# A change to a kernel

A Trainium2 kernel in raw Bass. Each change is traced through the code before it is run; then its result is given, and at the end why.

## The inputs

From the reference program:

~~~python
kernel_name = 'mk_decoder_preln_d1_seqx_r4_6592c0'
~~~

The reference program's inputs, by name, type and shape:

~~~text
x: float32 [32, 100, 256]
ctx_1024: float32 [32, 361, 256]
mask_Bx1x1xS2_if1: int32 [32, 1, 1, 361]
L0_attn_wq: float32 [1024, 256]
L0_attn_wk: float32 [1024, 256]
L0_attn_wv: float32 [1024, 256]
L0_attn_wo: float32 [256, 1024]
L0_xattn_Wq: float32 [256, 256]
L0_xattn_bq: float32 [256]
L0_xattn_Wk: float32 [256, 256]
L0_xattn_bk: float32 [256]
L0_xattn_Wv: float32 [256, 256]
L0_xattn_bv: float32 [256]
L0_xattn_Wo: float32 [256, 256]
L0_xattn_bo: float32 [256]
L0_ffn_centroids: float32 [8, 256]
L0_ffn_w1: float32 [8, 256, 1024]
L0_ffn_b1: float32 [8, 1024]
L0_ffn_w2: float32 [8, 1024, 256]
L0_ffn_b2: float32 [8, 256]
L0_ffn_gamma: float32 [8, 256]
L0_ffn_beta: float32 [8, 256]
~~~

## The kernel

This version passes the check below. Parts that the changes do not touch are left out, as marked.

~~~python
from contextlib import ExitStack
import concourse.bass as bass
from concourse import mybir
F32 = mybir.dt.float32
F32R = mybir.dt.float32r
I32 = mybir.dt.int32
U32 = mybir.dt.uint32
ALU = mybir.AluOpType
ACT = mybir.ActivationFunctionType
AX_X = mybir.AxisListType.X
B, S, D = 32, 100, 256
KD = D // 128
EPS = 1e-5
H1, HD1 = 16, 64
O1 = H1 * HD1
QUAD = 4
QUADS = B // QUAD
QT_TOK = QUAD * S
GH = 4
GB = H1 // GH
GQ = QUAD * GB
ROWS = S * O1 // HD1
NT = O1 // 128
S2 = 361
S2E = S2 + 1
H2, HD2 = 16, 16
KT = [121, 121, 119]
KT0 = [0, 121, 242]
HG = 8
NEG = -1.0e30
E, F = 8, 1024
NF = F // 128
T = 256
TILES = (B * S + E * (T - 1)) // T
SLOTS = TILES * T
ROWW = D + 1
NO_TOKEN = 100000.0
def split3(pe, out, hi_l, lo_l, hi_r, lo_r, first, last):
    pe.matmul(out, hi_l, lo_r, start=first, stop=False)
    pe.matmul(out, lo_l, hi_r, start=False, stop=False)
    return pe.matmul(out, hi_l, hi_r, start=False, stop=last)
def constants(nc, c):
    with nc.semaphore("pool_step") as pool_step, nc.Block() as block:
        @block.gpsimd
        def _(pool):
            pool.memset(c.empty[:, 0:D], 0.0).then_inc(pool_step, 1)
            pool.memset(c.empty[:, D:ROWW], NO_TOKEN).then_inc(pool_step, 1)
            pool.memset(c.ident[:], 0.0).then_inc(pool_step, 1)
            pool.memset(c.neg_ident[:], 0.0).then_inc(pool_step, 1)
            pool.memset(c.minus_half[:], -0.5).then_inc(pool_step, 1)
            pool.memset(c.ones_f[:], 1.0).then_inc(pool_step, 1)
            pool.memset(c.before[:], 1.0).then_inc(pool_step, 1)
            pool.memset(c.head_of_8[:], 1.0).then_inc(pool_step, 1)
            pool.wait_ge(pool_step, 8)
            pool.affine_select(out=c.ident[:], in_=c.ident[:], compare_op=ALU.not_equal, fill=1.0, base=0,
                               pattern=[[-1, 128]], channel_multiplier=1).then_inc(pool_step, 1)
            pool.affine_select(out=c.neg_ident[:], in_=c.neg_ident[:], compare_op=ALU.not_equal, fill=-1.0, base=0,
                               pattern=[[-1, 128]], channel_multiplier=1).then_inc(pool_step, 1)
            pool.affine_select(out=c.before[:], in_=c.before[:], compare_op=ALU.is_gt, fill=0.0, base=0,
                               pattern=[[1, S]], channel_multiplier=-1).then_inc(pool_step, 1)
            pool.affine_select(out=c.head_of_8[:], in_=c.head_of_8[:], compare_op=ALU.is_ge, fill=0.0, base=0,
                               pattern=[[-HD2, HG]], channel_multiplier=1).then_inc(pool_step, 1)
            pool.wait_ge(pool_step, 12)
            pool.affine_select(out=c.head_of_8[:], in_=c.head_of_8[:], compare_op=ALU.is_ge, fill=0.0, base=HD2 - 1,
                               pattern=[[HD2, HG]], channel_multiplier=-1).then_inc(pool_step, 1)
            pool.wait_ge(pool_step, 13)
            pool.tensor_tensor(c.head_of[:], c.head_of_8[:, 0:4], c.head_of_8[:, 4:8], ALU.add).then_inc(pool_step, 1)
        @block.vector
        def _(dve):
            dve.wait_ge(pool_step, 8)
            dve.tensor_copy(c.ones_r[:], c.ones_f[:])
class Shared:
    pass
def reach(eng, semaphore, value):
    if isinstance(value, int) and value <= 0:
        return
    eng.wait_ge(semaphore, value)
def at_batch(tensor, b, cols):
    if isinstance(b, int):
        return tensor[:, b, cols]
    return tensor[:, bass.ds(b, 1), cols].rearrange("p b d -> p (b d)")
def self_attention(nc, c, x, wqkT, wvT, woT, v_dram, xs):
    with ExitStack() as ctx:
        def sb(name, shape, dt=F32):
            return ctx.enter_context(nc.sbuf_tensor(name, shape, dt))
        def psum(name, shape, dt=F32):
            return ctx.enter_context(nc.psum_tensor(name, shape, dt))
        def sem(name):
            return ctx.enter_context(nc.semaphore(name))
        PAD = 256 - 2 * S
        w_stage = sb("w_stage", [128, 2, KD, O1])
        w_hi = sb("w_hi", [128, 4, KD, O1], F32R)
        w_lo = sb("w_lo", [128, 4, KD, O1], F32R)
        stats = sb("stats", [S, QUAD, 6])
        mv = sb("mv", [S, QUAD, 2])
        var_eps = sb("var_eps", [S, QUAD])
        rstd = sb("rstd", [S, QUAD])
        xn = sb("xn", [S, QUAD, D])
        x_hi = sb("x_hi", [128, KD, QT_TOK], F32R)
        x_lo = sb("x_lo", [128, KD, QT_TOK], F32R)
        q_t = sb("q_t", [128, 2, ROWS])
        k_t = sb("k_t", [128, 2, ROWS])
        v_tok = sb("v_tok", [S, 2, O1])
        v_ext = sb("v_ext", [S, QUAD, H1, HD1 + 1])
        q_hi = sb("q_hi1", [128, 2, GH * S], F32R)
        k_pair = sb("k_pair", [128, 2, GH * 2 * S + PAD], F32R)
        row_max = sb("row_max", [S, 2, 2, GH])
        diag = sb("diag", [S, 2, GH, S], F32R)
        probs = sb("probs", [S, 2, GH * S])
        recip = sb("recip", [S, 2, GH])
        o_norm = sb("o_norm", [S, 2, GH * HD1])
        o_hi = sb("o_hi", [128, 2, ROWS // 2], F32R)
        o_lo = sb("o_lo", [128, 2, ROWS // 2], F32R)
        ps_p = [psum(f"ps_p{i}", [128, 512]) for i in range(2)]
        ps_s = [psum(f"ps_s{i}", [128, 512]) for i in range(2)]
        ps_t = [psum(f"ps_t{i}", [128, 512]) for i in range(2)]
        ps_o = [psum("ps_o", [128, 512]), ps_p[1]]
        ps_ot = psum("ps_ot", [128, 512])
        ps_y = [ps_p[0], ps_ot]
        dve_passed = sem("dve_passed_a")
        pool_passed = sem("pool_passed_a")
        x_first = sem("x_first")
        x_loaded = sem("x_loaded")
        w_loaded = [sem(f"w_loaded{i}") for i in range(4)]
        w_hi_ready = sem("w_hi_ready")
        w_lo_ready = sem("w_lo_ready")
        ones_ready = sem("ones_ready")
        stats_ready = sem("stats_ready")
        mv_ready = sem("mv_ready")
        eps_added = sem("eps_added")
        rstd_ready = sem("rstd_ready")
        xn_ready = sem("xn_ready")
        filled = sem("filled")
        drained_act = sem("drained_act")
        drained_dve = sem("drained_dve")
        v_stored = [sem(f"v_stored{i}") for i in range(QUAD)]
        v_loaded = [sem(f"v_loaded{i}") for i in range(QUAD)]
        pairs_cleared = sem("pairs_cleared")
        q_hi_ready = sem("q_hi_ready")
        k_pair_act = sem("k_pair_act")
        k_pair_dve = sem("k_pair_dve")
        scores_ready = sem("scores_ready")
        max_ready = sem("max_ready")
        diag_ready = sem("diag_ready")
        shifted_ready = sem("shifted_ready")
        probs_ready = sem("probs_ready")
        pv_ready = sem("pv_ready")
        recip_ready = sem("recip_ready")
        o_ready = sem("o_ready")
        ot_ready = sem("ot_ready")
        ot_copied_act = sem("ot_copied_act")
        ot_copied_dve = sem("ot_copied_dve")
        y_ready = sem("y_ready")
        x1_ready = sem("x1_ready")
        FQ, FV = KD, KD + 2 * NT
        FILLS = FV + 2 * QUAD
        def pair_keys(copy, r, a):
            rows = slice(64 * a, 64 * a + 64)
            out = k_pair[rows, r % 2, 0:GH * 2 * S].rearrange("p (h g j) -> p h g j", h=GH, g=2)[:, :, a, :]
            src = k_t[rows, r // GB, GH * S * (r % GB):GH * S * (r % GB + 1)]
            return copy(out, src.rearrange("p (h j) -> p h j", h=GH))
        def bank(f):
            return ps_s[f] if f < KD else ps_t[f % 2] if f < FQ + 2 else ps_p[f % 2]
        def values_in(r):
            return range(FV, FV + 4) if r < 0 else range(FV + 4 + 2 * r, FV + 6 + 2 * r) if r < 2 else ()
        ROUNDS = GQ // 2
        AHEAD = {ROUNDS + 1: (FQ, FQ + 1), ROUNDS + 2: (FQ + 2, FQ + 3)}
        TAIL = 3
        def batch_of(g):
            return 2 * (g // (2 * GB)) + g % 2
        def quarter_of(g):
            return g % (2 * GB) // 2
        def in_round(r):
            return (2 * r, 2 * r + 1) if 0 <= r < ROUNDS else ()
        def last_round_of_pair(r):
            return 0 <= r < ROUNDS and r % GB == GB - 1
        def spread(copy, f, a):
            t, dst = (f - FQ) // 2, (q_t if (f - FQ) % 2 == 0 else k_t)
            src = bank(f)[64 * a:64 * a + 64, 0:QT_TOK].rearrange("p (i s) -> p i s", s=S)
            for odd in range(2):
                out = dst[64 * odd:64 * odd + 64, :, :].rearrange("p i (s c) -> p i s c", c=H1)[:, :, :, 2 * t + a]
                ins = copy(out, src[:, odd::2, :])
            return ins
        def turned_part(g, a, odd):
            src = ps_ot[64 * a:64 * a + 64, 0:4 * S].rearrange("p (g w k two) -> p g w k two", g=2, w=2, two=2)
            base = quarter_of(g) * GH * S // 2
            hi, lo = (t[64 * odd:64 * odd + 64, :, base:base + GH * S // 2].rearrange(
                "p g (w a k) -> p g w a k", w=2, a=2)[:, :, :, a, :] for t in (o_hi, o_lo))
            return src[:, :, :, :, odd], hi, lo
        block = ctx.enter_context(nc.Block())
        @block.sync
        def _(sp):
            for q in range(QUADS):
                sp.dma_start(c.x[:, QUAD * q:QUAD * (q + 1), 0:D],
                             x[QUAD * q:QUAD * (q + 1)].rearrange("b s d -> s b d")
                             ).then_inc(x_loaded if q else x_first, 16)
            sp.wait_ge(x_loaded, 16 * (QUADS - 1))
            sp.dma_start(xs.rearrange("(k p) d -> p k d", p=128),
                         c.empty[:].unsqueeze(1).to_broadcast([128, SLOTS // 128, ROWW])).then_inc(c.xs_cleared, 16)
            with sp.Fori(0, QUADS) as q:
                for pair in (0, 2):
                    for i in (pair, pair + 1):
                        sp.wait_ge(drained_act, q * FILLS + (FV + 2 * i + 2))
                        sp.wait_ge(drained_dve, q * FILLS + (FV + 2 * i + 2))
                        sp.dma_start(v_dram[bass.ds(q * QUAD + i, 1)].rearrange("b s n -> s (b n)"),
                                     v_tok[:, i % 2, :]).then_inc(v_stored[i], 16)
                    for i in (pair, pair + 1):
                        sp.wait_ge(v_stored[i], q * 16 + 16)
                        sp.dma_start(v_ext[:, i, :, 0:HD1],
                                     v_dram[bass.ds(q * QUAD + i, 1)].rearrange(
                                         "b s n -> (b s n)").rearrange(
                                         "(h j d) -> j h d", j=S, d=HD1)).then_inc(v_loaded[i], 16)
        @block.scalar
        def _(act):
            for i, w in enumerate((wqkT[:, 0:O1], wqkT[:, O1:2 * O1], wvT, woT)):
                if i >= 2:
                    act.wait_ge(w_lo_ready, i - 1)
                act.dma_start(w_stage[:, i % 2].rearrange("p k n -> p (k n)").rearrange(
                    "p (k n) -> p k n", n=w.shape[1]), w.rearrange("(k p) n -> p k n", p=128)
                              ).then_inc(w_loaded[i], 16)
                if i >= 1:
                    act.wait_ge(w_loaded[i - 1], 16)
                    act.copy(w_hi[:, i - 1], w_stage[:, (i - 1) % 2]).then_inc(w_hi_ready, 1)
            act.wait_ge(pairs_cleared, 1)
            act.wait_ge(w_loaded[3], 16)
            act.copy(w_hi[:, 3], w_stage[:, 1]).then_inc(w_hi_ready, 1)
            def leading_bits(q):
                for k in range(KD):
                    act.wait_ge(filled, q * FILLS + (k + 1))
                    act.copy(x_hi[:, k], bank(k)[:, 0:QT_TOK]).then_inc(drained_act, 1)
            def heads_out(q, f):
                act.wait_ge(filled, q * FILLS + (f + 1))
                spread(act.copy, f, 0).then_inc(drained_act, 1)
            def round_operands(q, r):
                if r >= 2:
                    act.wait_ge(scores_ready, q * GQ + 2 * (r - 1))
                pair_keys(act.copy, r, 0).then_inc(k_pair_act, 1)
                act.copy(q_hi[:, r % 2], q_t[:, r // GB, GH * S * (r % GB):GH * S * (r % GB + 1)]
                         ).then_inc(q_hi_ready, 1)
# ... lines 240 to 283 left out
            def inverse_root(q):
                pool.wait_ge(mv_ready, q * QUAD + QUAD)
                pool.sem_inc(pool_passed, 1)
                pool.tensor_scalar(var_eps[:], mv[:, :, 1], EPS, None, ALU.add).then_inc(eps_added, 1)
                pool.wait_ge(eps_added, q + 1)
                pool.tensor_tensor(rstd[:], var_eps[:], c.minus_half[0:S, 0:QUAD], ALU.pow).then_inc(rstd_ready, 1)
# ... lines 290 to 306 left out
            def add_stats(q, i):
                dve.bn_stats(stats[:, i], at_batch(c.x, q * QUAD + i, slice(0, D))).then_inc(stats_ready, 1)
            def moments(q):
                dve.wait_ge(stats_ready, q * QUAD + QUAD)
                dve.sem_inc(dve_passed, 1)
                for i in range(QUAD):
                    dve.bn_aggr(mv[:, i], stats[:, i]).then_inc(mv_ready, 1)
            def low_bits(i):
                dve.wait_ge(w_hi_ready, i + 1)
                dve.tensor_tensor(w_lo[:, i], w_stage[:, i % 2], w_hi[:, i].bitcast(F32),
                                  ALU.subtract).then_inc(w_lo_ready, 1)
# ... lines 318 to 322 left out
            def normalize(q, i):
                dve.wait_ge(rstd_ready, q + 1)
                dve.tensor_scalar(xn[:, i], at_batch(c.x, q * QUAD + i, slice(0, D)), mv[:, i, 0:1],
                                  rstd[:, i:i + 1], ALU.subtract, ALU.mult).then_inc(xn_ready, 1)
# ... lines 327 to 333 left out
            def trailing_bits(q):
                for k in range(KD):
                    dve.wait_ge(drained_act, q * FILLS + (k + 1))
                    dve.tensor_tensor(x_lo[:, k], bank(k)[:, 0:QT_TOK], x_hi[:, k].bitcast(F32),
                                      ALU.subtract).then_inc(drained_dve, 1)
            def heads_out(q, f):
                dve.wait_ge(filled, q * FILLS + (f + 1))
                spread(dve.tensor_copy, f, 1).then_inc(drained_dve, 1)
# ... lines 342 to 410 left out
            def turn_x(q):
                pe.wait_ge(xn_ready, q * QUAD + QUAD)
                for k in range(KD):
                    for i in range(QUAD):
                        ins = pe.transpose(bank(k)[:, S * i:S * (i + 1)], xn[:, i, 128 * k:128 * (k + 1)],
                                           c.ident[0:S, 0:S])
                    ins.then_inc(filled, 1)
# ... lines 418 to 443 left out
                def head(src, g, h):
                    i = batch_of(g)
                    lo, r = 64 * (i % 2), (quarter_of(g) * GH + h) * S
                    return src[lo:lo + 64, i // 2, r:r + S]
# ... lines 448 to 536 left out
def row(b):
    return b if isinstance(b, int) else bass.ds(b, 1)
def cross_attention(nc, c, ctxT, mask, maskT, kb_dram, kd, qd, wq, wk, wv, wo, bq, bk, bv, bo):
    with ExitStack() as ctx:
        def sb(name, shape, dt=F32):
            return ctx.enter_context(nc.sbuf_tensor(name, shape, dt))
        def psum(name, shape, dt=F32):
            return ctx.enter_context(nc.psum_tensor(name, shape, dt))
        def sem(name):
            return ctx.enter_context(nc.semaphore(name))
        KP = KT[0]
# ... lines 548 to 644 left out
        FILLS = 9
        PACKS = 5
        def fill_of(b, f):
            if f == MT1:
                return b
            return b + 1 if f in (MT0, V0, V1, V2) else b + 2
        def exists(b, f):
            return not isinstance(b, int) or 0 <= fill_of(b, f) < B
        def bank(p, f):
            return ps_p[(FILLS * p + f) % 2]
# ... lines 655 to 666 left out
        def bank_free(pe, b, f):
            f -= 2
            if f < 0:
                b, f = b - 1, f + FILLS
            while isinstance(b, int) and b >= -2 and not exists(b, f):
                f -= 2
                if f < 0:
                    b, f = b - 1, f + FILLS
            if not isinstance(b, int) or b >= -2:
                emptied(pe, b, f)
        def more(b, ahead):
            return not isinstance(b, int) or b + ahead < B
# ... lines 679 to 687 left out
            def context(b, p):
                reach(sp, c_lo_ready, b - 1)
                src = ctxT[row(b)].rearrange("o (k p) s -> p (o k) s", p=128) if not isinstance(b, int) else (
                    ctxT[b].rearrange("(k p) s -> p k s", p=128))
                sp.dma_start(c_t[:, p], src).then_inc(ctx_loaded[p], 16)
# ... lines 693 to 736 left out
            def step(b, p):
                if more(b, 4):
                    context(b + 4, p)
                if more(b, 2):
                    store(b + 2, p)
                    pack(b + 2, p, 0)
                    pack(b + 2, p, 1)
# ... lines 744 to 774 left out
            def split_context(b, p):
                pool.wait_ge(ctx_loaded[p], (b - p) * 8 + 16)
                reach(pool, v_filled, (b - 2) * 3 + 3)
                reach(pool, k_filled, (b - 2) * 2 + 2)
                pool.sem_inc(pool_passed, 1)
                pool.tensor_copy(c_hi[:, p, :, 0:S2], c_t[:, p]).then_inc(c_hi_ready, 1)
                pool.wait_ge(c_hi_ready, b + 1)
                pool.tensor_tensor(c_lo[:, p, :, 0:S2], c_t[:, p], c_hi[:, p, :, 0:S2].bitcast(F32),
                                   ALU.subtract).then_inc(c_lo_ready, 1)
            def inverse_root(b):
                pool.wait_ge(mv_ready, b + 1)
                pool.sem_inc(pool_passed, 1)
                pool.tensor_scalar(var_eps[:], mv[:, 1:2], EPS, None, ALU.add).then_inc(eps_added, 1)
                pool.wait_ge(eps_added, b + 1)
                pool.tensor_tensor(rstd[:], var_eps[:], c.minus_half[0:S, 0:1], ALU.pow).then_inc(rstd_ready, 1)
            def add_output_bias(b):
                pool.wait_ge(xn_ready, b + 1)
                pool.sem_inc(pool_passed, 1)
                xb = at_batch(c.x, b, slice(0, D))
                pool.tensor_tensor(xb, xb, bo_sb[:], ALU.add).then_inc(bo_added, 1)
            def live(b, p):
                reach(pool, pv_ready, (b - 2) * 4 + 4)
                pool.sem_inc(pool_passed, 1)
                col = key_live[:, :, b:b + 1] if isinstance(b, int) else key_live[:, :, bass.ds(b, 1)]
                pool.tensor_copy(v_ext[:, p, :, :, HD2:HD2 + 1].rearrange("p k h o -> p k (h o)"),
                                 col.to_broadcast([KP, 3, H2])).then_inc(live_ready, 1)
# ... lines 801 to 808 left out
            def step(b, p):
                if more(b, 3):
                    inverse_root(b + 3)
                if more(b, 1):
                    live(b + 1, 1 - p)
                    add_output_bias(b + 1)
                if more(b, 3):
                    split_context(b + 3, 1 - p)
# ... lines 817 to 822 left out
            def x_turned(b, pp):
                act.wait_ge(xt_filled, b + 1)
                reach(act, q_filled, b)
                act.copy(x_t[:], bank(pp, XT)[:, 0:KD * S]).then_inc(xt_copied, 1)
            def queries(b, pp):
                act.wait_ge(q_filled, b + 1)
                reach(act, q_stored, (b - 1) * 64)
                for g in range(KD):
                    ins = act.activation(q_st[:, pp, 0, g], bank(pp, Q0)[:, S * g:S * (g + 1)], ACT.Identity,
                                         bias=bq_sb[:, g:g + 1])
                ins.then_inc(q_hi_ready, 1)
            def keys(b, pp, g):
                act.wait_ge(k_filled, b * 2 + (g + 1))
                reach(act, k_stored, (b - 1) * 16)
                act.activation(k_st[:, pp, 0, g], bank(pp, K0 + g)[:, 0:S2E], ACT.Identity,
                               bias=bk_sb[:, g:g + 1]).then_inc(k_hi_ready, 1)
            def values(b, pp, kt):
                f = (V0, V1, V2)[kt]
                act.wait_ge(v_filled, b * 3 + (kt + 1))
                if kt == 0:
                    reach(act, pv_ready, (b - 2) * 4 + 4)
                n = KT[kt]
                act.copy(v_ext[0:n, pp, kt, :, 0:HD2],
                         bank(1 - pp, f)[0:n, 0:D].rearrange("p (h d) -> p h d", h=H2)).then_inc(v_copied, 1)
            def maxima(b, p, half):
                f, it = (MT0, 1 - p) if half == 0 else (MT1, p)
                act.wait_ge(mt_filled, b * 2 + (half + 1))
                reach(act, max_placed[half], b * 16)
                act.activation(neg_max[:, half], bank(it, f)[0:HG, 0:S], ACT.Copy, scale=-1.0).then_inc(mt_copied, 1)
                act.wait_ge(mt_copied, b * 2 + (half + 1))
                reach(act, shifted_ready, (b - 2) * 12 + (6 * half + 6))
                act.dma_start(q2[97:98, p, 2 * half:2 * half + 2].rearrange("p u g (a s) -> p (u g a) s", a=2).bitcast(F32),
                              neg_max[:, half].unsqueeze(1).bitcast(F32)).then_inc(max_placed[half], 16)
            def exps(b, u, kt):
                if kt == 0:
                    reach(act, pv_ready, b * 4 + (u - 1))
                i = 3 * u + kt
                act.wait_ge(shifted_ready, b * 12 + (i + 1))
                act.sem_inc(act_passed, 1)
                act.activation(probs[0:KT[kt], u % 2, kt], ps_t[i % 2][0:KT[kt], 0:4 * S], ACT.Exp,
                               scale=HD2 ** -0.5).then_inc(probs_ready, 1)
            def raw_out(b):
                act.wait_ge(pv_ready, b * 4 + 4)
                reach(act, raw_turned, b)
                act.copy(o_raw[:], ps_o[:, 0:4 * S]).then_inc(raw_copied, 1)
            def turned_out(b):
                act.wait_ge(ot_ready, b + 1)
                reach(act, y_ready, b)
                for k in range(KD):
                    ins = act.activation(o_t[:, S * k:S * (k + 1)], ps_f[:, S * k:S * (k + 1)], ACT.Identity,
                                         bias=bv_sb[:, k:k + 1])
                ins.then_inc(ot_copied, 1)
# ... lines 875 to 929 left out
            def norm_stats(b):
                reach(dve, xn_ready, b)
                dve.bn_stats(stats[:], at_batch(c.x, b, slice(0, D))).then_inc(stats_ready, 1)
                dve.wait_ge(stats_ready, b + 1)
                dve.sem_inc(dve_passed, 1)
                dve.bn_aggr(mv[:], stats[:]).then_inc(mv_ready, 1)
            def normalize(b):
                dve.wait_ge(rstd_ready, b + 1)
                reach(dve, xt_filled, b)
                dve.tensor_scalar(xn[:], at_batch(c.x, b, slice(0, D)), mv[:, 0:1], rstd[:], ALU.subtract,
                                  ALU.mult).then_inc(xn_ready, 1)
            def keys(b, pp, g):
                dve.wait_ge(k_hi_ready, b * 2 + (g + 1))
                dve.scalar_tensor_tensor(out=k_st[:, pp, 1, g], in0=bank(pp, K0 + g)[:, 0:S2E],
                                         scalar=bk_sb[:, g:g + 1], in1=k_st[:, pp, 0, g].bitcast(F32),
                                         op0=ALU.add, op1=ALU.subtract).then_inc(k_lo_ready, 1)
            def queries(b, pp):
                dve.wait_ge(q_hi_ready, b + 1)
                for g in range(KD):
                    ins = dve.scalar_tensor_tensor(out=q_st[:, pp, 1, g], in0=bank(pp, Q0)[:, S * g:S * (g + 1)],
                                                   scalar=bq_sb[:, g:g + 1], in1=q_st[:, pp, 0, g].bitcast(F32),
                                                   op0=ALU.add, op1=ALU.subtract)
                ins.then_inc(q_lo_ready, 1)
            def maximum(b, p, h):
                if h % HG == 0:
                    reach(dve, mt_filled, (b - 2) * 2 + (h // HG + 1))
                dve.wait_ge(scores_ready, b * H2 + (h + 1))
                dve.sem_inc(dve_passed, 1)
                dve.reduce_max(row_max[:, p, h:h + 1], ps_s[h % 2][0:S, 0:S2], AX_X).then_inc(max_ready, 1)
            def maxima(b, p, first, end):
                for h in range(first, end):
                    maximum(b, p, h)
            def quotients(b):
                o = ps_f[0:S, 0:H2 * 32].rearrange("p (h d) -> p h d", h=H2)
                dve.wait_ge(raw_turned, b + 1)
                dve.reciprocal(recip[:], o[:, :, HD2]).then_inc(recip_ready, 1)
                dve.wait_ge(recip_ready, b + 1)
                dve.tensor_tensor(o_norm[:].rearrange("p (h d) -> p h d", h=H2), o[:, :, 0:HD2],
                                  recip[:].unsqueeze(2).to_broadcast([S, H2, HD2]), ALU.mult).then_inc(o_ready, 1)
            def residual(b):
                dve.wait_ge(y_ready, b + 1)
                dve.wait_ge(bo_added, b + 1)
                xb = at_batch(c.x, b, slice(0, D))
                dve.tensor_tensor(xb, ps_f[0:S, 0:D], xb, ALU.add).then_inc(x2_ready, 1)
            def route_stats(b):
                dve.wait_ge(x2_ready, b + 1)
                stats = (c.route_stats[:, b] if isinstance(b, int)
                         else c.route_stats[:, bass.ds(b, 1), :].rearrange("p b s -> p (b s)"))
                dve.bn_stats(stats, at_batch(c.x, b, slice(0, D)))
# ... lines 979 to 1040 left out
            def turn_x(b, p):
                bank_free(pe, b, XT)
                pe.wait_ge(xn_ready, fill_of(b, XT) + 1)
                for k in range(KD):
                    ins = pe.transpose(bank(p, XT)[:, S * k:S * (k + 1)], xn[:, 128 * k:128 * (k + 1)],
                                       c.ident[0:S, 0:S])
                ins.then_inc(xt_filled, 1)
            def queries(b, p):
                bank_free(pe, b, Q0)
                pe.wait_ge(xt_copied, fill_of(b, Q0) + 1)
                for g in range(KD):
                    for k in range(KD):
                        ins = pe.matmul(bank(p, Q0)[:, S * g:S * (g + 1)], wq_sb[:, k, 128 * g:128 * (g + 1)],
                                        x_t[:, S * k:S * (k + 1)], start=(k == 0), stop=(k == KD - 1))
                ins.then_inc(q_filled, 1)
            def keys(b, p, g):
                bank_free(pe, b, K0 + g)
                if g == 0:
                    pe.wait_ge(c_lo_ready, fill_of(b, K0) + 1)
                for k in range(KD):
                    cols = slice(128 * g, 128 * (g + 1))
                    ins = split3(pe, bank(p, K0 + g)[:, 0:S2E], wk_hi[:, k, cols], wk_lo[:, k, cols],
                                 c_hi[:, p, k], c_lo[:, p, k], k == 0, k == KD - 1)
                ins.then_inc(k_filled, 1)
            def values(b, p, kt):
                f = (V0, V1, V2)[kt]
                bank_free(pe, b, f)
                rows = slice(KT0[kt], KT0[kt] + KT[kt])
                for k in range(KD):
                    ins = split3(pe, bank(p, f)[0:KT[kt], 0:D], c_hi[:, 1 - p, k, rows], c_lo[:, 1 - p, k, rows],
                                 wv_hi[:, k], wv_lo[:, k], k == 0, k == KD - 1)
                ins.then_inc(v_filled, 1)
            def turn_maxima(b, p, half):
                f = MT1 if half else MT0
                n, par = fill_of(b, f), p if half else 1 - p
                bank_free(pe, b, f)
                pe.wait_ge(max_ready, n * H2 + (HG * half + HG))
                pe.transpose(bank(p, f)[0:HG, 0:S], row_max[:, par, HG * half:HG * (half + 1)],
                             c.ident[0:S, 0:S]).then_inc(mt_filled, 1)
            def scores(b, p, h):
                if h % HG == 0:
                    pe.wait_ge(packed[p][h // HG], (b - p) * (PACKS * 8) + PACKS * 16)
                reach(pe, max_ready, b * H2 + (h - 1))
                u, g, a = h // 4, h // 2 % 2, h % 2
                pe.matmul(ps_s[h % 2][0:S, 0:S2E], q2[0:97, p, u, g, S * a:S * (a + 1)], k2[0:97, p, u, g],
                          start=True, stop=True).then_inc(scores_ready, 1)
# ... lines 1087 to 1108 left out
            def turn_raw(b):
                pe.wait_ge(raw_copied, b + 1)
                reach(pe, x2_ready, b)
                for u in range(4):
                    ins = pe.transpose(ps_f[0:S, 128 * u:128 * (u + 1)], o_raw[:, S * u:S * (u + 1)], c.ident[:])
                ins.then_inc(raw_turned, 1)
            def turn_out(b):
                pe.wait_ge(o_ready, b + 1)
                for k in range(KD):
                    ins = pe.transpose(ps_f[:, S * k:S * (k + 1)], o_norm[:, 128 * k:128 * (k + 1)],
                                       c.ident[0:S, 0:S])
                ins.then_inc(ot_ready, 1)
            def project(b):
                pe.wait_ge(ot_copied, b + 1)
                for k in range(KD):
                    ins = pe.matmul(ps_f[0:S, 0:D], o_t[:, S * k:S * (k + 1)], wo_sb[:, k, :],
                                    start=(k == 0), stop=(k == KD - 1))
                ins.then_inc(y_ready, 1)
# ... lines 1127 to 1145 left out
                def maximum_of(*heads):
                    for h in heads:
                        if nxt:
                            scores(b + 1, 1 - p, h)
# ... lines 1150 to 1209 left out
def over_batches(eng, emit):
    emit(0, 0)
    emit(1, 1)
    with eng.Fori(1, B // 2 - 2) as i:
        emit(i * 2, 0)
        emit(i * 2 + 1, 1)
    for b in range(B - 4, B):
        emit(b, b % 2)
def expert_buffers(nc, c, ctx):
    def sb(name, shape):
        return ctx.enter_context(nc.sbuf_tensor(name, shape, F32))
    c.w1_sb = sb("w1_sb", [128, 2, KD, F])
    c.w2_sb = sb("w2_sb", [128, 2, NF, D])
    c.gam = sb("gam", [128, KD, E])
    c.bet = sb("bet", [128, KD, E])
    c.b1_sb = sb("b1_sb", [128, NF, E])
    c.b2_sb = sb("b2_sb", [128, E, D])
    c.cen = sb("cen", [128, E, D])
    c.tables = ctx.enter_context(nc.semaphore("tables4"))
    c.w_loaded = [ctx.enter_context(nc.semaphore(f"w4_loaded{p}")) for p in range(2)]
def expert_of(eng, c, j):
    return eng.value_load(c.tile_expert[0:1, j:j + 1] if isinstance(j, int)
                          else c.tile_expert[0:1, bass.ds(j, 1)], min_val=0, max_val=E - 1)
def load_weights(sp, c, e, p, w1, w2):
    sp.dma_start(c.w1_sb[:, p], w1[bass.ds(e, 1)].rearrange("o (k p) n -> p (o k) n", p=128)
                 ).then_inc(c.w_loaded[p], 16)
    sp.dma_start(c.w2_sb[:, p], w2[bass.ds(e, 1)].rearrange("o (k p) n -> p (o k) n", p=128)
                 ).then_inc(c.w_loaded[p], 16)
def route(nc, c, centT, xs, w1, w2, gamma, beta, b1, b2, centroids):
    with ExitStack() as ctx:
        def sb(name, shape, dt=F32):
            return ctx.enter_context(nc.sbuf_tensor(name, shape, dt))
        def psum(name, shape, dt=F32):
            return ctx.enter_context(nc.psum_tensor(name, shape, dt))
        def sem(name):
            return ctx.enter_context(nc.semaphore(name))
        MAXT = (B * S + T - 1) // T
# ... lines 1247 to 1330 left out
        def _(act):
            for q in range(QUADS):
                act.wait_ge(turned, q + 1)
                if q >= 2:
                    act.wait_ge(aff_ready, q - 1)
                for k in range(KD):
                    ins = act.copy(f_t[:, q % 2, k], ps_x[2 * (q % 2) + k][:, 0:QT_TOK])
                ins.then_inc(copied, 1)
        @block.tensor
        def _(pe):
            def turn(q):
                pe.wait_ge(feats_ready, q + 1)
                if q >= 2:
                    pe.wait_ge(copied, q - 1)
                for k in range(KD):
                    for i in range(QUAD):
                        ins = pe.transpose(ps_x[2 * (q % 2) + k][:, S * i:S * (i + 1)],
                                           feats[:, q % 2, i, 128 * k:128 * (k + 1)], c.ident[0:S, 0:S])
                ins.then_inc(turned, 1)
            def affinity(q):
                pe.wait_ge(copied, q + 1)
                if q >= 2:
                    pe.wait_ge(aff_copied, q - 1)
                for i in range(QUAD):
                    for k in range(KD):
                        ins = pe.matmul(ps_a[q % 2][0:S, E * i:E * (i + 1)], f_t[:, q % 2, k, S * i:S * (i + 1)],
                                        cent[:, k, :], start=(k == 0), stop=(k == KD - 1))
                ins.then_inc(aff_ready, 1)
# ... lines 1359 to 1372 left out
            def collect(q):
                dve.wait_ge(aff_ready, q + 1)
                dve.tensor_copy(aff[:, QUAD * q:QUAD * (q + 1)],
                                ps_a[q % 2][0:S, 0:QUAD * E].rearrange("p (b e) -> p b e", e=E)).then_inc(aff_copied, 1)
# ... lines 1377 to 1389 left out
            def link(ins):
                n[0] += 1
                ins.then_inc(chain, 1)
                dve.wait_ge(chain, n[0])
            def over_e(t):
                return t.unsqueeze(2).to_broadcast([S, B, E])
            def over_b(t):
                return t.unsqueeze(1).to_broadcast([S, B, E])
# ... lines 1398 to 1408 left out
            while step < B:
                dst = scan[k % 2]
                dve.tensor_copy(dst[:, 0:step], src[:, 0:step])
                link(dve.tensor_tensor(dst[:, step:B], src[:, step:B], src[:, 0:B - step], ALU.add))
                src, step, k = dst, 2 * step, k + 1
            link(dve.tensor_tensor(more[:], src[:, B - 1].unsqueeze(2).to_broadcast([S, E, MAXT]),
                                   steps[:].unsqueeze(1).to_broadcast([S, E, MAXT]), ALU.is_gt))
            link(dve.tensor_reduce(n_tiles[:], more[:], AX_X, ALU.add))
            end, step, j = n_tiles, 1, 0
            while step < E:
                dst = ends[j % 2]
                dve.tensor_copy(dst[:, 0:step], end[:, 0:step])
                link(dve.tensor_tensor(dst[:, step:E], end[:, step:E], end[:, 0:E - step], ALU.add))
                end, step, j = dst, 2 * step, j + 1
            link(dve.tensor_tensor(start[:], end[:], n_tiles[:], ALU.subtract))
            link(dve.tensor_scalar(start[:], start[:], float(T), None, ALU.mult))
            link(dve.tensor_tensor(pos[:], src[:], totals[:], ALU.subtract))
            link(dve.tensor_tensor(pos[:], ps_b[0:S, 0:B * E].rearrange("p (b e) -> p b e", e=E), pos[:], ALU.add))
            link(dve.tensor_tensor(pos[:], pos[:], over_b(start[:]), ALU.add))
            link(dve.tensor_tensor(pos[:], pos[:], onehot[:], ALU.mult))
            link(dve.tensor_reduce(slot_f[:], pos[:], AX_X, ALU.add))
            dve.tensor_copy(slot[:], slot_f[:]).then_inc(slot_ready, 1)
            link(dve.tensor_tensor(past[:], end[0:1].unsqueeze(1).to_broadcast([1, TILES + 1, E]),
                                   tile_no[:].unsqueeze(2).to_broadcast([1, TILES + 1, E]), ALU.is_le))
            link(dve.tensor_reduce(expert_f[:], past[:], AX_X, ALU.add))
            link(dve.tensor_scalar(expert_f[:], expert_f[:], float(E - 1), None, ALU.min))
            dve.tensor_copy(c.tile_expert[:], expert_f[:]).then_inc(experts_ready, 1)
def experts(nc, c, xs, w1, w2, out):
    with ExitStack() as ctx:
        def sb(name, shape, dt=F32):
            return ctx.enter_context(nc.sbuf_tensor(name, shape, dt))
        def psum(name, shape, dt=F32):
            return ctx.enter_context(nc.psum_tensor(name, shape, dt))
        def sem(name):
            return ctx.enter_context(nc.semaphore(name))
        NH = T // 128
        HID_ACT, HID_DVE = (0, 2, 4, 6, 7), (1, 3, 5)
        rows = sb("rows", [128, 2, NH, ROWW])
        stats = sb("stats4", [128, NH, 6])
        mv = sb("mv4", [128, NH, 2])
        var_eps = sb("var_eps4", [128, NH])
        rstd = sb("rstd4", [128, NH])
        feats = sb("feats4", [128, NH, D])
        xhat = sb("xhat", [128, NH, D])
        prod = sb("prod", [128, NH, D])
        z = sb("z", [128, NH])
        ez = sb("ez", [128, NH])
        alpha = sb("alpha", [128, 2, NH])
        xf = sb("xf", [128, 2, NH, D])
        token = sb("token", [128, 2, NH], U32)
        h_in = sb("h_in", [128, 2, KD, T])
        hid = sb("hid", [128, NF, T])
        y = sb("y", [128, NH, D])
        res = sb("res", [128, 2, NH, D])
        ps_x = psum("psd_x", [128, KD * T])
        ps_h = [psum(f"psd_h{i}", [128, 512]) for i in range(4)]
        ps_y = [psum(f"psd_y{i}", [128, 512]) for i in range(NH)]
        act_passed = sem("act_passed4")
        dve_passed = sem("dve_passed4")
        pool_passed = sem("pool_passed4")
        rows_loaded = [sem(f"rows4_loaded{p}") for p in range(2)]
        stats_ready = sem("stats4_ready")
        mv_ready = sem("mv4_ready")
        eps_added = sem("eps4_added")
        rstd_ready = sem("rstd4_ready")
        feats_ready = sem("feats4_ready")
        xhat_ready = sem("xhat_ready")
        prod_ready = sem("prod_ready")
        z_ready = sem("z_ready")
        ez_ready = sem("ez_ready")
        alpha_step = sem("alpha_step")
        xf_ready = sem("xf_ready")
        token_ready = sem("token_ready")
        turned = sem("turned4")
        h_in_ready = sem("h_in_ready")
        hid_filled = sem("hid_filled")
        hid_act = sem("hid_act")
        hid_dve = sem("hid_dve")
        y_filled = sem("y_filled")
        y_ready = sem("y4_ready")
        res_ready = sem("res_ready")
        scattered = [sem(f"scattered{p}") for p in range(2)]
        def over_tiles(eng, emit):
            emit(0, 0, False)
            emit(1, 1, False)
            with eng.Fori(1, TILES // 2 - 1) as i:
                emit(i * 2, 0, False)
                emit(i * 2 + 1, 1, False)
            emit(TILES - 2, 0, False)
            emit(TILES - 1, 1, True)
        block = ctx.enter_context(nc.Block())
        @block.sync
        def _(sp):
            def load_rows(j, p):
                reach(sp, xf_ready, j - 1)
                reach(sp, token_ready, j - 1)
                src = xs[j * T:(j + 1) * T, :] if isinstance(j, int) else xs[bass.ds(j * T, T), :]
                sp.dma_start(rows[:, p], src.rearrange("(t r) d -> r t d", r=128)).then_inc(rows_loaded[p], 16)
            load_rows(0, 0)
            def load(j, p, last):
                if not (isinstance(j, int) and j < 2):
                    e = expert_of(sp, c, j)
                    reach(sp, y_filled, NH * (j - 1))
                    load_weights(sp, c, e, p, w1, w2)
                if not last:
                    load_rows(j + 1, 1 - p)
            over_tiles(sp, load)
        @block.gpsimd
        def _(pool):
            def inverse_root(n):
                pool.wait_ge(mv_ready, n * NH + NH)
                pool.sem_inc(pool_passed, 1)
                pool.tensor_scalar(var_eps[:], mv[:, :, 1], EPS, None, ALU.add).then_inc(eps_added, 1)
                pool.wait_ge(eps_added, n + 1)
                pool.tensor_tensor(rstd[:], var_eps[:], c.minus_half[:, 0:NH], ALU.pow).then_inc(rstd_ready, 1)
            def prepare(j, p):
                inverse_root(j * 2)
                pool.wait_ge(feats_ready, j + 1)
                reach(pool, res_ready, NH * (j - 1))
                pool.tensor_tensor(xf[:, p], rows[:, p, :, 0:D], feats[:], ALU.add).then_inc(xf_ready, 1)
                inverse_root(j * 2 + 1)
            def finish(j, p):
                for t in range(NH):
                    pool.wait_ge(res_ready, NH * j + (t + 1))
                    pool.sem_inc(pool_passed, 1)
                    pool.indirect_dma_start(
                        out=out, out_offset=bass.IndirectOffsetOnAxis(ap=token[:, p, t:t + 1], axis=0),
                        in_=res[:, p, t, :], in_offset=None, bounds_check=B * S - 1,
                        oob_is_err=False).then_inc(scattered[p], 16)
            prepare(0, 0)
            def step(j, p, last):
                if not last:
                    prepare(j + 1, 1 - p)
                finish(j, p)
            over_tiles(pool, step)
            for p in range(2):
                pool.wait_ge(scattered[p], 16 * NH * (TILES // 2))
        @block.scalar
        def _(act):
            act.wait_ge(c.tables, 16 * 5)
            def prepare(j, p):
                e = expert_of(act, c, j)
                act.wait_ge(turned, j + 1)
                act.sem_inc(act_passed, 1)
                for k in range(KD):
                    ins = act.activation(h_in[:, p, k], ps_x[:, T * k:T * (k + 1)], ACT.Identity,
                                         bias=c.bet[:, k, bass.ds(e, 1)], scale=c.gam[:, k, bass.ds(e, 1)])
                ins.then_inc(h_in_ready, 1)
                act.wait_ge(z_ready, j + 1)
                act.activation(ez[:], z[:], ACT.Exp, scale=-1.0).then_inc(ez_ready, 1)
            prepare(0, 0)
            def step(j, p, last):
                e = expert_of(act, c, j)
                for f in HID_ACT:
                    act.wait_ge(hid_filled, NF * j + (f + 1))
                    if f == 0:
                        reach(act, y_filled, NH * j)
                    act.sem_inc(act_passed, 1)
                    act.activation(hid[:, f], ps_h[f % 4][:, 0:T], ACT.Relu,
                                   bias=c.b1_sb[:, f, bass.ds(e, 1)]).then_inc(hid_act, 1)
                if not last:
                    prepare(j + 1, 1 - p)
            over_tiles(act, step)
        @block.vector
        def _(dve):
            dve.wait_ge(c.tables, 16 * 5)
            def moments(n, src):
                for t in range(NH):
                    dve.bn_stats(stats[:, t], src[:, t, 0:D]).then_inc(stats_ready, 1)
                dve.wait_ge(stats_ready, n * NH + NH)
                dve.sem_inc(dve_passed, 1)
                for t in range(NH):
                    dve.bn_aggr(mv[:, t], stats[:, t]).then_inc(mv_ready, 1)
            def normalize(n, dst, src, ready):
                dve.wait_ge(rstd_ready, n + 1)
                for t in range(NH):
                    ins = dve.tensor_scalar(dst[:, t], src[:, t, 0:D], mv[:, t, 0:1], rstd[:, t:t + 1], ALU.subtract,
                                            ALU.mult)
                ins.then_inc(ready, 1)
            def features(j, p):
                dve.wait_ge(rows_loaded[p], (j - p) * 8 + 16)
                reach(dve, xf_ready, j)
                moments(j * 2, rows[:, p])
            def again(j, p):
                normalize(j * 2, feats, rows[:, p], feats_ready)
                dve.wait_ge(feats_ready, j + 1)
                dve.sem_inc(dve_passed, 1)
                moments(j * 2 + 1, feats)
            def center(j, p):
                reach(dve, turned, j)
                normalize(j * 2 + 1, xhat, feats, xhat_ready)
            def weigh(j, p):
                e = expert_of(dve, c, j)
                reach(dve, ez_ready, j)
                dve.tensor_tensor(prod[:], feats[:], c.cen[:, bass.ds(e, 1), :].to_broadcast([128, NH, D]),
                                  ALU.mult).then_inc(prod_ready, 1)
                dve.wait_ge(prod_ready, j + 1)
                dve.tensor_reduce(z[:], prod[:], AX_X, ALU.add).then_inc(z_ready, 1)
                reach(dve, res_ready, NH * (j - 1))
                dve.wait_ge(rows_loaded[p], (j - p) * 8 + 16)
                reach(dve, scattered[p], (j - p) * 16)
                dve.tensor_copy(token[:, p], rows[:, p, :, D]).then_inc(token_ready, 1)
                dve.wait_ge(ez_ready, j + 1)
                dve.tensor_scalar(ez[:], ez[:], 1.0, None, ALU.add).then_inc(alpha_step, 1)
                dve.wait_ge(alpha_step, 2 * j + 1)
                dve.reciprocal(alpha[:, p], ez[:]).then_inc(alpha_step, 1)
            features(0, 0)
            again(0, 0)
            center(0, 0)
            weigh(0, 0)
            def step(j, p, last):
                e = expert_of(dve, c, j)
                for f in HID_DVE:
                    dve.wait_ge(hid_filled, NF * j + (f + 1))
                    if f == 1:
                        reach(dve, y_filled, NH * j)
                    dve.tensor_scalar(hid[:, f], ps_h[f % 4][:, 0:T], c.b1_sb[:, f, bass.ds(e, 1)], 0.0, ALU.add,
                                      ALU.max).then_inc(hid_dve, 1)
                    if f == 1 and not last:
                        features(j + 1, 1 - p)
                if not last:
                    again(j + 1, 1 - p)
                    center(j + 1, 1 - p)
                    weigh(j + 1, 1 - p)
                e = expert_of(dve, c, j)
                dve.wait_ge(alpha_step, 2 * j + 2)
                dve.wait_ge(xf_ready, j + 1)
                reach(dve, scattered[p], (j - p) * 16)
                for t in range(NH):
                    dve.wait_ge(y_filled, NH * j + (t + 1))
                    dve.tensor_tensor(y[:, t], ps_y[t][:, 0:D], c.b2_sb[:, bass.ds(e, 1), :].rearrange(
                        "p o d -> p (o d)"), ALU.add).then_inc(y_ready, 1)
                for t in range(NH):
                    dve.wait_ge(y_ready, NH * j + (t + 1))
                    dve.scalar_tensor_tensor(out=res[:, p, t], in0=y[:, t], scalar=alpha[:, p, t:t + 1],
                                             in1=xf[:, p, t], op0=ALU.mult, op1=ALU.add).then_inc(res_ready, 1)
            over_tiles(dve, step)
        @block.tensor
        def _(pe):
            def turn(j, p):
                pe.wait_ge(xhat_ready, j + 1)
                reach(pe, h_in_ready, j)
                for k in range(KD):
                    for t in range(NH):
                        ins = pe.transpose(ps_x[:, T * k + 128 * t:T * k + 128 * (t + 1)],
                                           xhat[:, t, 128 * k:128 * (k + 1)], c.ident[:])
                ins.then_inc(turned, 1)
            def copied(j, f):
                if f in HID_ACT:
                    pe.wait_ge(hid_act, len(HID_ACT) * j + HID_ACT.index(f) + 1)
                else:
                    pe.wait_ge(hid_dve, len(HID_DVE) * j + HID_DVE.index(f) + 1)
            turn(0, 0)
            def step(j, p, last):
                pe.wait_ge(c.w_loaded[p], (j - p) * 16 + 32)
                pe.wait_ge(h_in_ready, j + 1)
                for f in range(NF):
                    if f >= 4:
                        copied(j, f - 4)
                    for k in range(KD):
                        ins = pe.matmul(ps_h[f % 4][:, 0:T], c.w1_sb[:, p, k, 128 * f:128 * (f + 1)], h_in[:, p, k],
                                        start=(k == 0), stop=(k == KD - 1))
                    ins.then_inc(hid_filled, 1)
                reach(pe, y_ready, NH * j)
                for t in range(NH):
                    for f in range(NF):
                        if t == 0:
                            copied(j, f)
                        ins = pe.matmul(ps_y[t][:, 0:D], hid[:, f, 128 * t:128 * (t + 1)], c.w2_sb[:, p, f, :],
                                        start=(f == 0), stop=(f == NF - 1))
                    ins.then_inc(y_filled, 1)
                    if t == 0 and not last:
                        turn(j + 1, 1 - p)
            over_tiles(pe, step)
def build(nc, ins, out):
    c = Shared()
    with ExitStack() as ctx:
        def sb(name, shape, dt=F32):
            return ctx.enter_context(nc.sbuf_tensor(name, shape, dt))
        c.x = sb("x_all", [S, B, ROWW])
        c.ident = sb("ident", [128, 128])
        c.neg_ident = sb("neg_ident", [128, 128])
        c.ones_f = sb("ones_f", [128, 128])
        c.ones_r = sb("ones_r", [128, 128], F32R)
        c.before = sb("before", [S, S])
        c.head_of_8 = sb("head_of_8", [128, HG])
        c.head_of = sb("head_of", [128, 4])
        c.route_stats = sb("route_stats", [S, B, 6])
        c.minus_half = sb("minus_half", [128, B])
        v_dram = nc.dram_tensor("v_rows", (B, S, O1), F32, kind="Internal").ap()
        xs = nc.dram_tensor("routed_rows", (SLOTS, ROWW), F32, kind="Internal").ap()
        c.tile_expert = sb("tile_expert", [1, TILES + 1], I32)
        c.empty = sb("empty", [128, ROWW])
        c.xs_cleared = ctx.enter_context(nc.semaphore("xs_cleared"))
        constants(nc, c)
        self_attention(nc, c, ins["x"], ins["wqkT"], ins["wvT"], ins["woT"], v_dram, xs)
        kb_dram = nc.dram_tensor("key_bias_rows", (B, S2E), F32, kind="Internal").ap()
        kd = nc.dram_tensor("packed_keys", (2, 2, 128, KD * S2E), F32, kind="Internal").ap()
        qd = nc.dram_tensor("packed_queries", (2, 2, 128, KD, 2 * S), F32, kind="Internal").ap()
        cross_attention(nc, c, ins["contextT"], ins["mask"], ins["maskT"], kb_dram, kd, qd, ins["wq2T"], ins["wk2T"], ins["wv2T"],
                        ins["wo2T"], ins["bq"], ins["bk"], ins["bv"], ins["bo"])
        with ExitStack() as late:
            expert_buffers(nc, c, late)
            route(nc, c, ins["centT"], xs, ins["w1"], ins["w2"], ins["gamma"], ins["beta"], ins["b1"], ins["b2"],
                  ins["centroids"])
            experts(nc, c, xs, ins["w1"], ins["w2"], out.rearrange("b s d -> (b s) d"))
def kernel(**inputs):
    import numpy as _np
    import concourse.bacc as _bacc
    from concourse import mybir as _mybir
    from concourse.bass_utils import run_bass_kernel_spmd as _run
    a = {k: _np.asarray(v) for k, v in inputs.items()}
    lay = {
        "x": a["x"],
        "wqkT": _np.concatenate([a["L0_attn_wq"].T, a["L0_attn_wk"].T], axis=1),
        "wvT": a["L0_attn_wv"].T,
        "woT": a["L0_attn_wo"].T,
        "contextT": a["ctx_1024"].transpose(0, 2, 1),
        "mask": a["mask_Bx1x1xS2_if1"].reshape(B, S2),
        "maskT": a["mask_Bx1x1xS2_if1"].reshape(B, S2).T,
        "wq2T": a["L0_xattn_Wq"].T.reshape(D, 2, 4, 2, 16).transpose(0, 1, 3, 4, 2).reshape(D, D),
        "wk2T": a["L0_xattn_Wk"].T.reshape(D, 2, 4, 2, 16).transpose(0, 1, 3, 4, 2).reshape(D, D),
        "wv2T": a["L0_xattn_Wv"].T.reshape(D, 2, 4, 32).transpose(0, 2, 1, 3).reshape(D, D),
        "wo2T": a["L0_xattn_Wo"].T.reshape(2, 4, 32, D).transpose(1, 0, 2, 3).reshape(D, D),
        "bq": a["L0_xattn_bq"].reshape(2, 4, 2, 16).transpose(0, 2, 3, 1).reshape(KD, 128).T,
        "bk": a["L0_xattn_bk"].reshape(2, 4, 2, 16).transpose(0, 2, 3, 1).reshape(KD, 128).T,
        "bv": a["L0_xattn_bv"].reshape(2, 4, 32).transpose(1, 0, 2).reshape(KD, 128).T,
        "bo": a["L0_xattn_bo"],
        "centT": a["L0_ffn_centroids"].T,
        "centroids": a["L0_ffn_centroids"],
        "w1": a["L0_ffn_w1"],
        "w2": a["L0_ffn_w2"],
        "gamma": a["L0_ffn_gamma"].reshape(E, KD, 128).transpose(2, 1, 0),
        "beta": a["L0_ffn_beta"].reshape(E, KD, 128).transpose(2, 1, 0),
        "b1": a["L0_ffn_b1"].reshape(E, NF, 128).transpose(2, 1, 0),
        "b2": a["L0_ffn_b2"],
    }
    nc = _bacc.Bacc("TRN2", target_bir_lowering=False, num_devices=1)
    arrays, ins = {}, {}
    for name, v in lay.items():
        v = _np.ascontiguousarray(v)
        arrays[f"in_{name}"] = v
        ins[name] = nc.dram_tensor(f"in_{name}", v.shape, _mybir.dt.from_np(v.dtype), kind="ExternalInput").ap()
    out = nc.dram_tensor("out_0", (B, S, D), F32, kind="ExternalOutput").ap()
    build(nc, ins, out)
    r = _run(nc, [arrays], core_ids=[0])
    return r.results[0]["out_0"]
~~~

## The check

Each version is built for the chip and then run in the instruction-level simulator with its race detector on. The run must end, and the outputs must be finite and agree with the reference within bounds. A version can fail by a data race, a semaphore race, a deadlock, NaN or inf, wrong values, a read of memory that it has not written, or a refusal by the build. The simulator fills memory that was never written with NaN and refuses most reads of bytes that still belong to an earlier tile.

## Change 1, to the kernel above

~~~diff
--- before.py
+++ after.py
@@ -30,7 +30,7 @@
 NEG = -1.0e30
 E, F = 8, 1024
 NF = F // 128
-T = 256
+T = 128
 TILES = (B * S + E * (T - 1)) // T
 SLOTS = TILES * T
 ROWW = D + 1
~~~

### Trace

1. The diff has one hunk, `T = 256` to `T = 128`. Through it change `TILES`, `SLOTS`, the `xs` shape and its clearing DMA, `MAXT` and the slot arithmetic in `route`. In `experts` it changes `NH`, every buffer with an `NH` or `T` dimension, `ps_x`, `ps_y`, and every wait or increment count that is per tile.

2. Sizes. `TILES` was (3200 + 2040)//256 = 20 and is now (3200 + 1016)//128 = 32. `SLOTS` goes from 5120 to 4096, and `SLOTS // 128` = 32 is whole. Eight experts, each rounded up to 128, need at most 32 tiles, so the slots suffice. `MAXT` becomes (3200 + 127)//128 = 25, so `more` holds 8·25 values, 800 bytes per partition if fp32. The expert buffers shrink by more than that. Space closes here.

3. Trip structure. `over_tiles` emits tiles 0 and 1, loops i = 1..14 for tiles 2..29, then emits 30 and 31. All 32 tiles are covered, and p equals j % 2.

4. Shapes. `NH` = 1. `rows` is [128, 2, 1, 257], and `(t r) d -> r t d` with r = 128 gives [128, 1, 257]. `minus_half[:, 0:NH]` is [128, 1], matching `var_eps`. The broadcast to [128, 1, D] is legal.

5. PSUM. `ps_x` is now [128, 256], 1 KiB, half a bank. Could `ps_h[0]` share its bank if the allocator packs? The Trainium skill does not say how these tensors are placed. Assume packing: `ps_h[i]` would start at 1024 + 2048·i, its used columns 0:128 stay in one bank, and `ps_y[0]` at 9216 ends at 10240, a bank end. `turn(j + 1)` writes `ps_x` only after `copied(j, f)` for all eight f, so the `ps_h` reads are done. The next writes to `ps_h` follow `pe.wait_ge(h_in_ready, j + 1)`, after ScalarE's read of `ps_x`. No collision arises even when packed.

6. Weight and row counts. `load_weights` adds 32 per tile; tile 2 waits `(j - p) * 16 + 32` = 64, correct. `load_rows` adds 16 per tile; `(j - p) * 8 + 16` is 16 at j = 0 and 32 at j = 2, correct. Neither contains `NH`, and neither producer did.

7. Counts with `NH`. SP waits `y_filled` at `NH * (j - 1)`: for tile 2 this is 1, tile 0 finished. PE waits `y_ready` at `NH * j`, every earlier tile evacuated. Pool waits `mv_ready` at `n * NH + NH`, with one increment per `moments`. `res_ready` at `NH * (j - 1)` covers tile j - 2. These scale correctly.

8. Scatter count. Does `scattered[p]` scale too? `finish` runs `for t in range(NH):` and each DMA does `.then_inc(scattered[p], 16)`. One tile therefore formerly added 32 and now adds 16. Before tile j, (j - p)/2 tiles of that parity have scattered, so the total available is (j - p)·8. The consumers in `weigh` and at the end of `step` still say `reach(dve, scattered[p], (j - p) * 16)`, with the old factor 2 baked in.

9. First trips on VectorE. `weigh(0, 0)` and `weigh(1, 1)` ask for 0, and `reach` returns. In `step(1, 1, False)`, `weigh(2, 0)` reaches `reach(dve, scattered[0], 32)`. Pool's `finish(0, 0)` gives 16. The next increment of `scattered[0]` is in `finish(2, 0)`, which waits `pool.wait_ge(res_ready, NH * j + (t + 1))` = 3. The third `res_ready` comes from VectorE's `step(2, 0)`, behind the stuck wait. VectorE waits for 32 while the count stays at 16.

10. The others at that point. ScalarE, given `turned` 3, can finish `prepare(2, 0)` through `ez_ready` 3. PE completes tile 1's `y_filled`, then waits for `y_ready` 2, which VectorE would produce after `weigh(2, 0)`. Pool waits for `res_ready` 2 in `finish(1, 1)`. No engine can release VectorE. The last wait, 16·`NH`·16 = 256 per parity, matches 16 tiles of 16 but is never reached.

11. Earlier faults. In tiles 0 and 1 the remaining waits still cover `feats`, `mv`, `xf`, `hid` and `token`. `PE` still waits for every `copied` before its y matmul. The omitted parts of `route` cannot be judged, though its printed slot arithmetic multiplies by `float(T)` consistently.

12. Weighing. The `scattered` wait fails on every schedule and for any routing, since it depends only on counts. An unseen builder refusal is merely possible. The forecast is a hang in the expert phase, at VectorE's `weigh(2, 0)`.

Verdict before the run: it deadlocks (chance of passing: 2 in 100).

### Result

The version deadlocked.

~~~text
DeadlockException: Deadlock detected!
simulate(): machine quiescent with 16 timeline(s) still parked — deadlock:
  Core 0: PL waits for DVE, DVE waits for PL.
  The program has branches, so an instruction said to be still to come may never run.
  Core 0: PL is stuck at I-8196 (EventSemaphore, just before kernel.py:1534): res_ready (Sem247) is 1 and must be >= 2. DVE I-9069 (TensorScalarPtr, kernel.py:1643) would add 1, but comes 9 instructions after I-9044, where DVE is stuck; 4 more instructions would add to it.
  Core 0: DVE is stuck at I-9044 (TensorCopy, kernel.py:1610): scattered0 (Sem248) is 16 and must be >= 32. PL I-8234 (DMACopy, kernel.py:1534) would add 16, but comes 18 instructions after I-8196, where PL is stuck; 1 more instruction would add to it.
  Core 0: SP is stuck at I-9937 (FusedRegOps, just before kernel.py:1506): token_ready (Sem239) is 2 and must be >= 3. DVE I-9044 (TensorCopy, kernel.py:1610) would add 1, but DVE is stuck at it; 3 more instructions would add to it.
  C
~~~

## Trying a fix

Steps 8 to 10 found this fault. The message shows VectorE at `scattered0` 16 of 32, Pool at `res_ready` 1 of 2, and SP at `token_ready` 2 of 3, before its cut. A repair can put `NH` into both `scattered[p]` counts, in `weigh` and `step`.

~~~diff
--- before.py
+++ after.py
@@ -1607,5 +1607,5 @@
                 reach(dve, res_ready, NH * (j - 1))
                 dve.wait_ge(rows_loaded[p], (j - p) * 8 + 16)
-                reach(dve, scattered[p], (j - p) * 16)
+                reach(dve, scattered[p], (j - p) * (8 * NH))
                 dve.tensor_copy(token[:, p], rows[:, p, :, D]).then_inc(token_ready, 1)
                 dve.wait_ge(ez_ready, j + 1)
@@ -1634,5 +1634,5 @@
                 dve.wait_ge(alpha_step, 2 * j + 2)
                 dve.wait_ge(xf_ready, j + 1)
-                reach(dve, scattered[p], (j - p) * 16)
+                reach(dve, scattered[p], (j - p) * (8 * NH))
                 for t in range(NH):
                     dve.wait_ge(y_filled, NH * j + (t + 1))
~~~

With `NH` at 1 both waits ask for `(j - p) * 8`, so `weigh(2, 0)` needs the 16 that `finish(0, 0)` supplies, and later tiles need every earlier scatter of their parity. `token` and `res` stay guarded, and no space is added. The remaining risk is a fault hidden by the hang: a race with only one row block per tile, or left-out lines of `route` that assume the old tile size. The printed counts all scale, so a pass is likely. Chance of passing: 88 in 100.

The patched version passed the check.

The run confirms that the counts close and that `T = 128` passes in the simulator; the patched version was not run on a chip. The patch cures the fault. It still waits for every earlier scatter of the same buffer, adds no further order and gives up no part of the change. Neither hunk was tested alone. No further place to mend shows in the printed lines.

## Why change 1 failed

The rule comes from the code: a wait target must not exceed what its producers can have added without the waiting engine going on, and it must still count every scatter it guards. Before the change, `NH` was 2, so each tile added 32 and the target `(j - p) * 16` equalled what the `(j - p)/2` earlier tiles of that parity add. With `NH` at 1 they add only half of it.

A chip would hang as well (not run), since plain counting makes the wait unsatisfiable; the Trainium skill's page "Debugging Trainium Hangs" names unsatisfiable semaphore waits as a usual cause.

The trace in hindsight. The forecast of the trace was right, by the right cause. Step 8 decided it and step 9 placed it at the exact wait.

Step 1 says too much in "every wait or increment count that is per tile": the `scattered` targets, written `(j - p) * 16`, do not change with `T`, as step 8 finds. Step 2 sets the growth of `more` against the expert buffers that shrink, but `more` is used in `route`, and the buffers sized by `NH` or `T` are allocated later in `experts`, so that saving does not make room for it.

Step 10 is false in "then waits for `y_ready` 2". After tile 1, PE runs `turn(2, 0)` and enters tile 2's `f` loop. At f = 5 it calls `copied(2, 1)`, which needs `hid_dve` 7, while VectorE has given 6. The `y_ready` wait stands after that loop. Step 10's Pool statement holds.

Step 5 rested on an assumed PSUM packing and step 11 left omitted parts of `route` open. The patched version keeps `T = 128` and passed, so neither fails the check.

To carry over. When a tile size changes how many DMAs or other incrementing instructions a tile has, recompute each semaphore's increment per tile and compare it with every wait target, looking for literals such as `16` that hide the old count.
